# A change to a kernel

A Trainium2 kernel in Tile for eight cores. Each change is traced through the code before it is run; then its result is given, and at the end why.

## The inputs

From the reference program:

~~~python
kernel_name = 'mk_seq_postln_d1_jaxref_r4_e660eb'
~~~

The reference program's inputs, by name, type and shape, before any split over the cores:

~~~text
L0_attn_x: bfloat16 [4, 1024, 256]
L0_attn_norm_scale: bfloat16 [256]
L0_attn_w_in: bfloat16 [256, 1024]
L0_attn_conv_w: bfloat16 [4, 1, 512]
L0_attn_conv_b: bfloat16 [512]
L0_attn_A_log: bfloat16 [512, 16]
L0_attn_D: bfloat16 [512]
L0_attn_w_xproj: bfloat16 [512, 48]
L0_attn_w_dt: bfloat16 [16, 512]
L0_attn_b_dt: bfloat16 [512]
L0_attn_w_out: bfloat16 [512, 256]
L0_ffn_norm_weight: bfloat16 [256]
L0_ffn_router_w: bfloat16 [8, 256]
L0_ffn_sw1: bfloat16 [256, 1024]
L0_ffn_sb1: bfloat16 [1024]
L0_ffn_sw2: bfloat16 [1024, 256]
L0_ffn_sb2: bfloat16 [256]
L0_ffn_ew1: bfloat16 [8, 256, 1024]
L0_ffn_eb1: bfloat16 [8, 1024]
L0_ffn_ew2: bfloat16 [8, 1024, 256]
L0_ffn_eb2: bfloat16 [8, 256]
~~~

## The kernel

This version passes the check below.

~~~python
import contextlib
import concourse.tile as tile
import concourse.bass as bass
from concourse import mybir
from concourse.kernels.custom_comms.mesh import (
    tile_mesh_allgather_device,
    tile_mesh_alltoall_device,
)
BF = mybir.dt.bfloat16
F32 = mybir.dt.float32
FR = mybir.dt.float32r
A = mybir.AluOpType
F = mybir.ActivationFunctionType
AX = mybir.AxisListType
GROUPS = [list(range(8))]
T = 256
NCH = 4
NB = T // 128
EARLY = [8, 0, 1, 2, 3, 4]
LATE = [5, 6, 7]
EORDER = [8, 0, 1, 2, 3, 4, 5, 6, 7]
def input_shard_spec():
    return {
        "L0_attn_A_log": ("core_a", None),
        "L0_attn_D": ("core_a",),
        "L0_attn_b_dt": ("core_a",),
        "L0_attn_w_dt": (None, "core_a"),
    }
def kernel(tc, ins, outs):
    nc = tc.nc
    V, S, G, PE = nc.vector, nc.scalar, nc.gpsimd, nc.tensor
    P = lambda n: ins["L0_attn_" + n].ap()
    Q = lambda n: ins["L0_ffn_" + n].ap()
    out = outs[0]
    pid = nc.sync.partition_id()
    b = nc.sync.snap(pid % 4)
    h = nc.sync.snap(pid // 4)
    hoff = nc.sync.snap(h * 256)
    ooff = nc.sync.snap(256 - h * 256)
    with contextlib.ExitStack() as st:
        pool = lambda name, bufs, **k: st.enter_context(tc.tile_pool(name=name, bufs=bufs, **k))
        cst = pool("cst", 1)
        dram = pool("dram", 2, space=bass.MemoryType.DRAM)
        ps = pool("ps", 1, space=bass.MemoryType.PSUM)
        sb = pool("sb", 2)
        frcm = tc.tile_pool(name="frp", bufs=1)
        frp = frcm.__enter__()
        st.enter_context(tc.manual_schedule(engines={mybir.EngineType.Activation, mybir.EngineType.SP}))
        W = lambda shape: ps.tile(shape, F32, name="w", tag="w", bufs=5)
        dma = nc.sync.dma_start
        col = lambda ap: ap.rearrange("(k p) -> p k", p=128)
        x_sb = frp.tile([128, 8, 256], BF, name="x_sb")
        xv = P("x")[bass.ds(b, 1), :, :].rearrange("o (n p) d -> p (o n) d", p=128)
        dma(out=x_sb[:, 0:2, :], in_=xv[:, 0:2, :])
        w_in = P("w_in").rearrange("(k p) c -> p k c", p=128)
        win_sb = frp.tile([128, 2, 768], BF, name="win_sb")
        dma(out=win_sb[:, :, 0:256], in_=w_in[:, :, bass.ds(hoff, 256)])
        cw = P("conv_w").rearrange("k o c -> o k c")
        cwb = frp.tile([128, 4, 512], BF, name="cwb")
        dma(out=cwb[:, :, 0:256], in_=cw[:, :, bass.ds(hoff, 256)].broadcast_to([128, 4, 256]))
        dma(out=win_sb[:, :, 256:512], in_=w_in[:, :, bass.ds(ooff, 256)])
        dma(out=cwb[:, :, 256:512], in_=cw[:, :, bass.ds(ooff, 256)].broadcast_to([128, 4, 256]))
        ns_bf = frp.tile([128, 2], BF, name="ns_bf")
        dma(out=ns_bf[:], in_=col(P("norm_scale")))
        cb_bf = frp.tile([128, 4], BF, name="cb_bf")
        dma(out=cb_bf[:, 0:2], in_=col(P("conv_b")[bass.ds(hoff, 256)]))
        dma(out=cb_bf[:, 2:4], in_=col(P("conv_b")[bass.ds(ooff, 256)]))
        wx_bf = frp.tile([128, 4, 48], BF, name="wx_bf")
        wxp = P("w_xproj")
        dma(out=wx_bf[:, 0:2, :], in_=wxp[bass.ds(hoff, 256), :].rearrange("(k p) n -> p k n", p=128))
        dma(out=wx_bf[:, 2:4, :], in_=wxp[bass.ds(ooff, 256), :].rearrange("(k p) n -> p k n", p=128))
        wdt_bf = frp.tile([16, 256], BF, name="wdt_bf")
        dma(out=wdt_bf[:], in_=P("w_dt"))
        bdt_bf = frp.tile([128, 2], BF, name="bdt_bf")
        dma(out=bdt_bf[:], in_=col(P("b_dt")))
        alog_bf = frp.tile([128, 2, 16], BF, name="alog_bf")
        dma(out=alog_bf[:], in_=P("A_log").rearrange("(k p) n -> p k n", p=128))
        d_bf = frp.tile([128, 2], BF, name="d_bf")
        dma(out=d_bf[:], in_=col(P("D")))
        dma(out=win_sb[:, :, 512:768], in_=w_in[:, :, bass.ds(nc.sync.snap(hoff + 512), 256)])
        dma(out=x_sb[:, 2:8, :], in_=xv[:, 2:8, :])
        identf = cst.tile([128, 128], F32, name="identf")
        G.memset(identf[:], 1.0)
        G.affine_select(out=identf[:], in_=identf[:], compare_op=A.is_equal, fill=0.0, base=0, pattern=[[-1, 128]], channel_multiplier=1)
        ident = cst.tile([128, 128], FR, name="ident")
        V.tensor_copy(ident[:], identf[:])
        neghalf = cst.tile([128, 8], F32, name="neghalf")
        G.memset(neghalf[:], -0.5)
        iota8 = cst.tile([128, 8], F32, name="iota8")
        G.iota(iota8[:], pattern=[[1, 8]], base=0, channel_multiplier=0, allow_small_or_imprecise_dtypes=True)
        zero = cst.tile([128, 8], F32, name="zero")
        G.memset(zero[:], 0.0)
        def f32of(src, shape, name, eng=G, dt=F32):
            t = cst.tile(shape, dt, name=name)
            eng.tensor_copy(t[:], src[:])
            return t
        hnT = frp.tile([128, 2, 3 + 1024], FR, name="hnT")
        for k in range(2):
            G.tensor_copy(hnT[:, k, 0:3], zero[:, 0:3])
        ss = cst.tile([128, 8], F32, name="ss")
        rr = cst.tile([128, 8], F32, name="rr")
        ns = cst.tile([128, 2], F32, name="ns")
        V.tensor_copy(ns[:], ns_bf[:])
        def rms_stat(j0, j1):
            n = j1 - j0
            sq = frp.tile([128, n, 256], F32, name="sqf", bufs=1)
            V.tensor_tensor(sq[:], x_sb[:, j0:j1, :], x_sb[:, j0:j1, :], A.mult)
            V.reduce_sum(ss[:, j0:j1], sq[:], axis=AX.X)
            G.tensor_scalar(ss[:, j0:j1], ss[:, j0:j1], 1.0 / 256, 1e-5, A.mult, A.add)
            G.tensor_tensor(rr[:, j0:j1], ss[:, j0:j1], neghalf[:, 0:n], A.pow)
        def rms_apply(i, act):
            hn = frp.tile([128, 256], FR, name="hn", bufs=2)
            V.tensor_scalar(hn[:], x_sb[:, i, :], rr[:, i : i + 1], None, A.mult)
            pt = W([128, 2, 128])
            for k in range(2):
                PE.matmul(pt[:, k, :], hn[:, 128 * k : 128 * k + 128], ident[:], start=True, stop=True)
            for k in range(2):
                o = hnT[:, k, 3 + 128 * i : 3 + 128 * i + 128]
                if act:
                    S.activation(o, pt[:, k, :], F.Copy, scale=ns[:, k : k + 1])
                else:
                    V.tensor_scalar(o, pt[:, k, :], ns[:, k : k + 1], None, A.mult)
        rms_stat(0, 2)
        wk = frp.tile([128, 2, 4, 512], FR, name="wk")
        for hh in range(2):
            for k in range(2):
                sl = slice(256 * hh, 256 * hh + 256)
                for tp in range(2):
                    eng = V if k == 0 else G
                    tsl = slice(2 * tp, 2 * tp + 2)
                    eng.tensor_tensor(wk[:, k, tsl, sl], win_sb[:, k, None, sl].broadcast_to([128, 2, 256]), cwb[:, tsl, sl], A.mult)
        rms_apply(0, True)
        rms_apply(1, True)
        cb = f32of(cb_bf, [128, 4], "cb", V)
        wx = f32of(wx_bf, [128, 4, 48], "wx", V, dt=FR)
        wdt = f32of(wdt_bf, [16, 256], "wdt", V, dt=FR)
        bdt = f32of(bdt_bf, [128, 2], "bdt", V)
        an = cst.tile([128, 2, 16], F32, name="an")
        S.activation(an[:], alog_bf[:], F.Exp)
        V.tensor_scalar(an[:], an[:], -1.0, None, A.mult)
        df = f32of(d_bf, [128, 2], "df")
        diagD = cst.tile([128, 2, 128], FR, name="diagD")
        for k in range(2):
            G.tensor_scalar(diagD[:, k, :], identf[:], df[:, k : k + 1], 1.0, A.mult, A.mult)
        wres = frp.tile([128, 2, 256], FR, name="wres")
        G.tensor_copy(wres[:], win_sb[:, :, 512:768])
        carry = [[cst.tile([128, 16], F32, name=f"carry{p}{g}") for g in range(2)] for p in range(2)]
        L = {"w": {}}
        def load_expert(e, pl):
            t1 = pl.tile([128, 2, 1024], BF, name=f"w1_{e}", bufs=1)
            s1 = Q("sw1") if e == 8 else Q("ew1")[e]
            dma(out=t1[:], in_=s1.rearrange("(k p) n -> p k n", p=128))
            t2 = pl.tile([128, 8, 256], BF, name=f"w2_{e}", bufs=1)
            s2 = Q("sw2") if e == 8 else Q("ew2")[e]
            dma(out=t2[:], in_=s2.rearrange("(k p) n -> p k n", p=128))
            L["w"][e] = (t1, t2)
        ch = {j: {} for j in range(NCH)}
        def conv(j):
            c = ch[j]
            t0 = j * T
            xs = sb.tile([128, 2, T], FR, name="xs", bufs=3)
            xo = frp.tile([128, 2, T], FR, name="xo", bufs=3)
            for g in range(4):
                pc = W([128, T])
                i = 0
                for k in range(2):
                    for tap in range(4):
                        PE.matmul(pc[:], wk[:, k, tap, 128 * g : 128 * g + 128], hnT[:, k, t0 + tap : t0 + tap + T], start=i == 0, stop=i == 7)
                        i += 1
                S.activation((xs if g < 2 else xo)[:, g % 2, :], pc[:], F.Silu, bias=cb[:, g : g + 1])
            c["xs"], c["xo"] = xs, xo
        def convres(j):
            c = ch[j]
            t0 = j * T
            res = sb.tile([128, 2, T], F32, name="res", bufs=4)
            pc = W([128, 2, T])
            for g in range(2):
                for k in range(2):
                    PE.matmul(pc[:, g, :], wres[:, k, 128 * g : 128 * g + 128], hnT[:, k, t0 + 3 : t0 + 3 + T], start=k == 0, stop=k == 1)
            S.activation(res[:], pc[:], F.Silu)
            c["res"] = res
        def proj(j):
            c = ch[j]
            xg = lambda g: (c["xs"] if g < 2 else c["xo"])[:, g % 2, :]
            pp = W([48, T])
            for g in range(4):
                PE.matmul(pp[:], wx[:, g, :], xg(g), start=g == 0, stop=g == 3)
            pr = sb.tile([48, T], FR, name="pr", bufs=3)
            V.tensor_copy(pr[:], pp[:])
            pb = W([128, NB, 16])
            for tb in range(NB):
                for g in range(4):
                    PE.matmul(pb[:, tb, :], xg(g)[:, 128 * tb : 128 * tb + 128], wx[:, g, 16:32], start=g == 0, stop=g == 3)
            bT = sb.tile([128, NB, 16], F32, name="bT", bufs=4)
            V.tensor_copy(bT[:], pb[:])
            cd = dram.tile([16, T], F32, name="cd", bufs=4)
            dma(out=cd[:], in_=pr[32:48, :].bitcast(F32))
            c["pr"], c["bT"], c["cd"] = pr, bT, cd
        def delta(j):
            c = ch[j]
            pd = W([128, 2, T])
            for g in range(2):
                PE.matmul(pd[:, g, :], wdt[:, 128 * g : 128 * g + 128], c["pr"][0:16, :], start=True, stop=True)
            dl = sb.tile([128, 2, T], F32, name="dl", bufs=4)
            for g in range(2):
                S.activation(dl[:, g, :], pd[:, g, :], F.Softplus, bias=bdt[:, g : g + 1])
            c["dl"] = dl
        def ufront(j):
            c = ch[j]
            u = sb.tile([128, 2, T], FR, name="u", bufs=1)
            V.tensor_tensor(u[:], c["dl"][:], c["xs"][:].bitcast(F32), A.mult)
            uT = sb.tile([128, NB, 2, 128], FR, name="uT", bufs=2)
            pu = W([128, NB, 2, 128])
            for tb in range(NB):
                for g in range(2):
                    PE.matmul(pu[:, tb, g, :], u[:, g, 128 * tb : 128 * tb + 128], ident[:], start=True, stop=True)
            S.activation(uT[:], pu[:], F.Copy)
            c["uT"] = uT
        def mkdiag(j, n0):
            c = ch[j]
            r = []
            for tb in range(NB):
                dg = sb.tile([128, 4, 128], FR, name="dg", bufs=6)
                eng = V if j == 0 else G
                eng.tensor_tensor(dg[:], identf[:, None, :].broadcast_to([128, 4, 128]), c["bT"][:, tb, n0 : n0 + 4, None].broadcast_to([128, 4, 128]), A.mult)
                r.append(dg)
            c["dg", n0] = r
        def bcast(j, n0):
            t = sb.tile([128, 4, T], F32, name="cbc", bufs=3)
            dma(out=t[:], in_=ch[j]["cd"][n0 : n0 + 4, :][None].broadcast_to([128, 4, T]))
            ch[j]["cb", n0] = t
        NQ = 8 * NCH
        qd = lambda s: (s // 8, 4 * ((s % 8) // 2), s % 2)
        def q_exp(s):
            j, n0, g = qd(s)
            c = ch[j]
            for n in range(n0, n0 + 4):
                a = sb.tile([128, T], F32, name="a", bufs=10)
                S.activation(a[:], c["dl"][:, g, :], F.Exp, scale=an[:, g, n : n + 1])
                c["a", g, n] = a
        def q_ub(s):
            j, n0, g = qd(s)
            c = ch[j]
            if g == 0 and n0 == 0:
                c["y"] = ps.tile([128, 2, T], F32, name="y", tag="y", bufs=1)
                c["os"] = sb.tile([128, 8, 2, T // 8], FR, name="osend", bufs=1)
            ubs = []
            for m in range(2):
                ub = ps.tile([128, 2, T], F32, name="ub", tag="ub", bufs=2)
                for tb in range(NB):
                    PE.matmul(ub[:, :, 128 * tb : 128 * tb + 128], c["uT"][:, tb, g, :], c["dg", n0][tb][:, 2 * m : 2 * m + 2, :], start=True, stop=True)
                ubs.append(ub)
            c["ub"] = ubs
        def q_scan(s):
            j, n0, g = qd(s)
            c = ch[j]
            ht = sb.tile([128, 4, T], F32, name="ht", bufs=2)
            for n in range(4):
                init = 0.0 if j == 0 else carry[(j - 1) % 2][g][:, n0 + n : n0 + n + 1]
                V.tensor_tensor_scan(ht[:, n, :], c["a", g, n0 + n][:], c["ub"][n // 2][:, n % 2, :], init, A.mult, A.add)
            if j < NCH - 1:
                V.tensor_copy(carry[j % 2][g][:, n0 : n0 + 4], ht[:, :, T - 1])
            hc = sb.tile([128, 4, T], FR, name="hc", bufs=2)
            G.tensor_tensor(hc[:], ht[:], c["cb", n0][:], A.mult)
            c["hc", n0, g] = hc
        def q_sum(s):
            j, n0, g = qd(s)
            c = ch[j]
            if n0 == 0:
                PE.matmul(c["y"][:, g, :], diagD[:, g, :], c["xs"][:, g, :], start=g == 0, stop=False, skip_group_check=True)
            hc = c["hc", n0, g]
            for n in range(4):
                PE.matmul(c["y"][:, g, :], ident[:], hc[:, n, :], start=False, stop=n0 + n == 15, skip_group_check=True)
            if n0 == 12:
                V.tensor_tensor(
                    c["os"][:, :, g, :],
                    c["y"][:, g, :].rearrange("p (s i) -> p s i", s=8),
                    c["res"][:, g, :].rearrange("p (s i) -> p s i", s=8),
                    A.mult,
                )
                if g == 1:
                    recv = sb.tile([128, 2, 8, T // 8], FR, name="recv", bufs=1)
                    tile_mesh_alltoall_device(tc, recv[:], c["os"][:], "R p S g i -> S p g R i", replica_groups=GROUPS)
                    push_ffn(j, recv, s)
        def layernorm(src, dst, eps):
            lt = L["late"]
            stt = lt.tile([128, 6], F32, name="bst")
            V.bn_stats(stt[:], src[:])
            mv = lt.tile([128, 2], F32, name="bmv")
            V.bn_aggr(mv[:], stt[:])
            ve = lt.tile([128, 1], F32, name="bve")
            G.tensor_scalar(ve[:], mv[:, 1:2], 1.0, eps, A.mult, A.add)
            rs = lt.tile([128, 1], F32, name="brs")
            G.tensor_tensor(rs[:], ve[:], neghalf[:, 0:1], A.pow)
            V.tensor_scalar(dst[:], src[:], mv[:, 0:1], rs[:], A.subtract, A.mult)
        def ffn_a(s, j, recv):
            lt = L["late"]
            po = W([128, 256])
            rv = recv[:].rearrange("p g (h b) i -> p h g (b i)", h=2)
            for hh in range(2):
                for g in range(2):
                    PE.matmul(po[:], rv[:, hh, g, :], wout[:, 2 * hh + g, :], start=hh + g == 0, stop=hh + g == 2)
            y1 = lt.tile([128, 256], F32, name="y1")
            V.scalar_tensor_tensor(y1[:], x_own[:, j, :], 2.0, po[:], A.mult, A.add)
            x1 = lt.tile([128, 256], F32, name="x1")
            layernorm(y1, x1, 1e-5)
            sq = lt.tile([128, 256], F32, name="sq", bufs=1)
            V.tensor_tensor(sq[:], x1[:], x1[:], A.mult)
            sv = lt.tile([128, 1], F32, name="sv")
            V.reduce_sum(sv[:], sq[:], axis=AX.X)
            sv2 = lt.tile([128, 1], F32, name="sv2")
            G.tensor_scalar(sv2[:], sv[:], 1.0 / 256, 1e-8, A.mult, A.add)
            rs = lt.tile([128, 1], F32, name="rs2")
            G.tensor_tensor(rs[:], sv2[:], neghalf[:, 0:1], A.pow)
            nm = lt.tile([128, 256], FR, name="nm", bufs=1)
            V.tensor_scalar(nm[:], x1[:], rs[:], None, A.mult)
            s["nm"], s["x1"] = nm, x1
        def ffn_b(s):
            lt = L["late"]
            pt = W([128, 2, 128])
            for k in range(2):
                PE.matmul(pt[:, k, :], s["nm"][:, 128 * k : 128 * k + 128], ident[:], start=True, stop=True)
            nmr = lt.tile([128, 2, 128], FR, name="nmr", bufs=1)
            nmb = lt.tile([128, 2, 128], BF, name="nmb")
            for k in range(2):
                S.activation(nmr[:, k, :], pt[:, k, :], F.Copy, scale=nw[:, k : k + 1])
            G.tensor_copy(nmb[:], nmr[:].bitcast(F32))
            pl = W([128, 8])
            for k in range(2):
                PE.matmul(pl[:], nmr[:, k, :], rw[:, k, :], start=k == 0, stop=k == 1)
            lg = lt.tile([128, 8], F32, name="lg")
            V.tensor_scalar(lg[:], pl[:], -1.0, 85.0, A.mult, A.min)
            s["nmb"], s["lg"] = nmb, lg
        def ffn_c(s):
            lt = L["late"]
            ex = lt.tile([128, 8], F32, name="ex")
            S.activation(ex[:], s["lg"][:], F.Exp)
            pr1 = lt.tile([128, 8], F32, name="pr1")
            V.tensor_scalar(pr1[:], ex[:], 1.0, None, A.add)
            prb = lt.tile([128, 8], F32, name="prb")
            V.reciprocal(prb[:], pr1[:])
            m8 = lt.tile([128, 8], F32, name="m8")
            i8 = lt.tile([128, 8], mybir.dt.uint32, name="i8")
            V.max(m8[:], prb[:])
            V.max_index(i8[:], m8[:], prb[:])
            i8f = lt.tile([128, 2], F32, name="i8f")
            V.tensor_copy(i8f[:], i8[:, 0:2])
            dn = lt.tile([128, 1], F32, name="dn")
            V.tensor_scalar(dn[:], m8[:, 0:1], m8[:, 1:2], 1e-6, A.add, A.add)
            rd = lt.tile([128, 1], F32, name="rd")
            V.reciprocal(rd[:], dn[:])
            mk = lt.tile([128, 8], F32, name="mk")
            V.tensor_scalar(mk[:], iota8[:], i8f[:, 0:1], None, A.is_equal)
            mk2 = lt.tile([128, 8], F32, name="mk2")
            V.scalar_tensor_tensor(mk2[:], iota8[:], i8f[:, 1:2], mk[:], A.is_equal, A.add)
            wg = lt.tile([128, 9], F32, name="wg")
            V.scalar_tensor_tensor(wg[:, 0:8], prb[:], rd[:], mk2[:], A.mult, A.mult)
            V.memset(wg[:, 8:9], 1.0)
            wgr = lt.tile([128, 10], FR, name="wgr")
            V.tensor_copy(wgr[:, 0:9], wg[:])
            pw = W([9, 128])
            PE.matmul(pw[:], wgr[:, 0:9], ident[:], start=True, stop=True)
            wT = lt.tile([9, 128], BF, name="wT")
            V.tensor_copy(wT[:], pw[:])
            pb2 = W([128, 256])
            PE.matmul(pb2[:], wT[:], b2_bf[:], start=True, stop=True)
            acc = lt.tile([128, 256], F32, name="acc", bufs=2)
            V.tensor_tensor(acc[:], s["x1"][:], pb2[:], A.add)
            s["wg"], s["acc"] = wg, acc
        def ffn_e1(s, e):
            nmb = s["nmb"]
            w1 = L["w"][e][0]
            hT = L["late"].tile([128, 8, 128], BF, name="hT", bufs=2)
            be = 0 if e == 8 else 1 + e
            for m0 in range(0, 8, 4):
                ph = W([128, 4, 128])
                for m in range(m0, m0 + 4):
                    for k in range(2):
                        PE.matmul(ph[:, m - m0, :], w1[:, k, 128 * m : 128 * m + 128], nmb[:, k, :], start=k == 0, stop=k == 1)
                for m in range(m0, m0 + 4):
                    if m == 7:
                        V.tensor_scalar(hT[:, m, :], ph[:, m - m0, :], b1[:, be, m : m + 1], 0.0, A.add, A.max)
                    else:
                        S.activation(hT[:, m, :], ph[:, m - m0, :], F.Relu, bias=b1[:, be, m : m + 1])
            s["hT", e] = hT
        def ffn_e2(s, e):
            hT = s["hT", e]
            w2 = L["w"][e][1]
            po = W([128, 256])
            for m in range(8):
                PE.matmul(po[:], hT[:, m, :], w2[:, m, :], start=m == 0, stop=m == 7)
            acc2 = L["late"].tile([128, 256], F32, name="acc", bufs=2)
            V.scalar_tensor_tensor(acc2[:], po[:], s["wg"][:, e : e + 1], s["acc"][:], A.mult, A.add)
            s["acc"] = acc2
        def ffn_end(s, j):
            lt = L["late"]
            ob = lt.tile([128, 256], BF, name="ob")
            layernorm(s["acc"], ob, 1e-5)
            every = lt.tile([128, 8, 256], BF, name="every", bufs=1)
            tile_mesh_allgather_device(tc, every[:], ob[:], "R P F -> S P R F", replica_groups=GROUPS)
            i = T // 8
            for bb in range(4):
                dma(out=out[bb, T * j : T * j + T, :].rearrange("(r i) d -> i r d", r=8), in_=every[i * bb : i * bb + i, :, :])
        fifo = []
        def drain(now, maxn):
            n = 0
            while fifo and fifo[0][0] <= now and n < maxn:
                n += fifo.pop(0)[1]() or 0
        def push_ffn(j, recv, now):
            s = {}
            f = lambda t, fn, cost: fifo.append((t, lambda: (fn(), cost)[1]))
            f(now + 2, lambda: ffn_a(s, j, recv), 0)
            f(now + 3, lambda: ffn_b(s), 0)
            f(now + 4, lambda: ffn_c(s), 0)
            for i, e in enumerate(EORDER):
                def step(e=e, i=i):
                    ffn_e1(s, e)
                    if i:
                        ffn_e2(s, EORDER[i - 1])
                f(now + 4, step, 1)
            f(now + 4, lambda: ffn_e2(s, EORDER[-1]), 0)
            f(now + 4, lambda: ffn_end(s, j), 0)
        def late_loads():
            nonlocal x_own, wout, nw, rw, b1, b2_bf
            wout_bf = frp.tile([128, 4, 256], BF, name="wout_bf")
            dma(out=wout_bf[:], in_=P("w_out").rearrange("(k p) d -> p k d", p=128))
            x_own = cst.tile([128, NCH, 256], BF, name="x_own")
            for bb in range(4):
                dma(
                    out=x_own[32 * bb : 32 * bb + 32, :, :],
                    in_=P("x")[bb].rearrange("(j r i) d -> r i j d", j=NCH, r=8)[bass.ds(pid, 1)].rearrange("o i j d -> (o i) j d"),
                )
            nw_bf = frp.tile([128, 2], BF, name="nw_bf")
            dma(out=nw_bf[:], in_=col(Q("norm_weight")))
            rw_bf = frp.tile([128, 2, 8], BF, name="rw_bf")
            for k in range(2):
                dma(out=rw_bf[:, k, :], in_=Q("router_w")[:, 128 * k : 128 * k + 128].rearrange("e p -> p e"))
            b1_bf = frp.tile([128, 9, 8], BF, name="b1_bf")
            dma(out=b1_bf[:, 0, :], in_=Q("sb1").rearrange("(m p) -> p m", p=128))
            for e in range(8):
                dma(out=b1_bf[:, 1 + e, :], in_=Q("eb1")[e].rearrange("(m p) -> p m", p=128))
            b2_bf = cst.tile([9, 256], BF, name="b2_bf")
            dma(out=b2_bf[0:8, :], in_=Q("eb2"))
            dma(out=b2_bf[8:9, :], in_=Q("sb2")[None, :])
            wout = f32of(wout_bf, [128, 4, 256], "wout", dt=FR)
            nw = f32of(nw_bf, [128, 2], "nw")
            rw = f32of(rw_bf, [128, 2, 8], "rw", dt=FR)
            b1 = f32of(b1_bf, [128, 9, 8], "b1")
        x_own = wout = nw = rw = b1 = b2_bf = None
        conv(0)
        proj(0)
        convres(0)
        delta(0)
        ufront(0)
        mkdiag(0, 0)
        for n0 in (0, 4):
            bcast(0, n0)
        mkdiag(0, 4)
        q_ub(0)
        q_exp(0)
        q_exp(1)
        rms_stat(2, 8)
        for i in range(2, 8):
            rms_apply(i, False)
        late_loads()
        def phase_b():
            for j in range(1, NCH):
                conv(j)
                convres(j)
            for j in range(1, NCH):
                proj(j)
                delta(j)
            ufront(1)
            frcm.__exit__(None, None, None)
            L["late"] = st.enter_context(tc.tile_pool(name="late", bufs=2, reuse_waits="tile"))
        for s in range(NQ):
            j, n0, g = qd(s)
            if s + 2 < NQ:
                j2, n2, g2 = qd(s + 2)
                if g2 == 0 and n2 >= 4 or (g2 == 0 and n2 == 0):
                    if (j2, n2) not in ((0, 0), (0, 4)):
                        bcast(j2, n2)
                        mkdiag(j2, n2)
                q_exp(s + 2)
            q_scan(s)
            if s + 1 < NQ:
                q_ub(s + 1)
            if s >= 1:
                q_sum(s - 1)
            if s == 1:
                phase_b()
            if s >= 8 and s % 8 == 3 and j + 1 < NCH:
                ufront(j + 1)
            if 1 <= s <= 6:
                load_expert(EARLY[s - 1], cst)
            if 7 <= s <= 9:
                load_expert(LATE[s - 7], L["late"])
            drain(s, 2 if len(fifo) > 8 else 1)
        q_sum(NQ - 1)
        drain(10000, 10000)
~~~

## The check

Each version is built for the chip and then run in the instruction-level simulator with its race detector on. The run must end, and the outputs must be finite and agree with the reference within bounds. A version can fail by a data race, a semaphore race, a deadlock, NaN or inf, wrong values, a read of memory that it has not written, or a refusal by the build. The simulator fills memory that was never written with NaN and refuses most reads of bytes that still belong to an earlier tile. Tile gives a tile its slot at its first write; tiles of one tag take their slots in the order in which the code first writes them, while other ready work may be reordered; a deadlock over slots is found when the kernel is built.

## Change 1, to the kernel above

~~~diff
--- before.py
+++ after.py
@@ -52,6 +52,8 @@
         x_sb = frp.tile([128, 8, 256], BF, name="x_sb")
         xv = P("x")[bass.ds(b, 1), :, :].rearrange("o (n p) d -> p (o n) d", p=128)
         dma(out=x_sb[:, 0:2, :], in_=xv[:, 0:2, :])
+        ns_bf = frp.tile([128, 2], BF, name="ns_bf")
+        dma(out=ns_bf[:], in_=col(P("norm_scale")))
         w_in = P("w_in").rearrange("(k p) c -> p k c", p=128)
         win_sb = frp.tile([128, 2, 768], BF, name="win_sb")
         dma(out=win_sb[:, :, 0:256], in_=w_in[:, :, bass.ds(hoff, 256)])
@@ -60,8 +62,6 @@
         dma(out=cwb[:, :, 0:256], in_=cw[:, :, bass.ds(hoff, 256)].broadcast_to([128, 4, 256]))
         dma(out=win_sb[:, :, 256:512], in_=w_in[:, :, bass.ds(ooff, 256)])
         dma(out=cwb[:, :, 256:512], in_=cw[:, :, bass.ds(ooff, 256)].broadcast_to([128, 4, 256]))
-        ns_bf = frp.tile([128, 2], BF, name="ns_bf")
-        dma(out=ns_bf[:], in_=col(P("norm_scale")))
         cb_bf = frp.tile([128, 4], BF, name="cb_bf")
         dma(out=cb_bf[:, 0:2], in_=col(P("conv_b")[bass.ds(hoff, 256)]))
         dma(out=cb_bf[:, 2:4], in_=col(P("conv_b")[bass.ds(ooff, 256)]))
@@ -77,8 +77,8 @@
         dma(out=alog_bf[:], in_=P("A_log").rearrange("(k p) n -> p k n", p=128))
         d_bf = frp.tile([128, 2], BF, name="d_bf")
         dma(out=d_bf[:], in_=col(P("D")))
+        dma(out=x_sb[:, 2:8, :], in_=xv[:, 2:8, :])
         dma(out=win_sb[:, :, 512:768], in_=w_in[:, :, bass.ds(nc.sync.snap(hoff + 512), 256)])
-        dma(out=x_sb[:, 2:8, :], in_=xv[:, 2:8, :])
         identf = cst.tile([128, 128], F32, name="identf")
         G.memset(identf[:], 1.0)
         G.affine_select(out=identf[:], in_=identf[:], compare_op=A.is_equal, fill=0.0, base=0, pattern=[[-1, 128]], channel_multiplier=1)
@@ -103,34 +103,43 @@
         V.tensor_copy(ns[:], ns_bf[:])
         def rms_stat(j0, j1):
             n = j1 - j0
-            sq = frp.tile([128, n, 256], F32, name="sqf", bufs=1)
-            V.tensor_tensor(sq[:], x_sb[:, j0:j1, :], x_sb[:, j0:j1, :], A.mult)
-            V.reduce_sum(ss[:, j0:j1], sq[:], axis=AX.X)
+            for i in range(j0, j1):
+                junk = frp.tile([128, 256], BF, name="junk", bufs=2)
+                S.activation(junk[:], x_sb[:, i, :], F.Square, accum_out=ss[:, i : i + 1])
             G.tensor_scalar(ss[:, j0:j1], ss[:, j0:j1], 1.0 / 256, 1e-5, A.mult, A.add)
             G.tensor_tensor(rr[:, j0:j1], ss[:, j0:j1], neghalf[:, 0:n], A.pow)
-        def rms_apply(i, act):
-            hn = frp.tile([128, 256], FR, name="hn", bufs=2)
-            V.tensor_scalar(hn[:], x_sb[:, i, :], rr[:, i : i + 1], None, A.mult)
-            pt = W([128, 2, 128])
-            for k in range(2):
-                PE.matmul(pt[:, k, :], hn[:, 128 * k : 128 * k + 128], ident[:], start=True, stop=True)
-            for k in range(2):
-                o = hnT[:, k, 3 + 128 * i : 3 + 128 * i + 128]
-                if act:
-                    S.activation(o, pt[:, k, :], F.Copy, scale=ns[:, k : k + 1])
-                else:
-                    V.tensor_scalar(o, pt[:, k, :], ns[:, k : k + 1], None, A.mult)
+        def rms_apply(i0, heng, eeng):
+            pt = W([128, 2, 256])
+            for i in range(2):
+                hn = frp.tile([128, 256], FR, name="hn", bufs=2)
+                heng.tensor_scalar(hn[:], x_sb[:, i0 + i, :], rr[:, i0 + i : i0 + i + 1], 1.0, A.mult, A.mult)
+                for k in range(2):
+                    PE.matmul(pt[:, k, 128 * i : 128 * i + 128], hn[:, 128 * k : 128 * k + 128], ident[:], start=True, stop=True)
+            o = hnT[:, :, 3 + 128 * i0 : 3 + 128 * i0 + 256]
+            if eeng is S:
+                S.activation(o, pt[:], F.Copy)
+            else:
+                eeng.tensor_copy(o, pt[:])
         rms_stat(0, 2)
         wk = frp.tile([128, 2, 4, 512], FR, name="wk")
-        for hh in range(2):
-            for k in range(2):
-                sl = slice(256 * hh, 256 * hh + 256)
-                for tp in range(2):
-                    eng = V if k == 0 else G
-                    tsl = slice(2 * tp, 2 * tp + 2)
-                    eng.tensor_tensor(wk[:, k, tsl, sl], win_sb[:, k, None, sl].broadcast_to([128, 2, 256]), cwb[:, tsl, sl], A.mult)
-        rms_apply(0, True)
-        rms_apply(1, True)
+        def build_wk(hh, k, tp, eng):
+            sl = slice(256 * hh, 256 * hh + 256)
+            tsl = slice(2 * tp, 2 * tp + 2)
+            eng.tensor_tensor(wk[:, k, tsl, sl], wns[:, k, None, sl].broadcast_to([128, 2, 256]), cwb[:, tsl, sl], A.mult)
+        wns = frp.tile([128, 2, 512], F32, name="wns")
+        for k in range(2):
+            V.tensor_scalar(wns[:, k, 0:256], win_sb[:, k, 0:256], ns[:, k : k + 1], None, A.mult)
+        build_wk(0, 0, 0, V)
+        rms_apply(0, V, S)
+        build_wk(0, 1, 0, G)
+        build_wk(0, 0, 1, V)
+        build_wk(0, 1, 1, V)
+        for k in range(2):
+            V.tensor_scalar(wns[:, k, 256:512], win_sb[:, k, 256:512], ns[:, k : k + 1], None, A.mult)
+        build_wk(1, 0, 0, V)
+        build_wk(1, 1, 0, G)
+        build_wk(1, 0, 1, V)
+        build_wk(1, 1, 1, G)
         cb = f32of(cb_bf, [128, 4], "cb", V)
         wx = f32of(wx_bf, [128, 4, 48], "wx", V, dt=FR)
         wdt = f32of(wdt_bf, [16, 256], "wdt", V, dt=FR)
@@ -143,7 +152,8 @@
         for k in range(2):
             G.tensor_scalar(diagD[:, k, :], identf[:], df[:, k : k + 1], 1.0, A.mult, A.mult)
         wres = frp.tile([128, 2, 256], FR, name="wres")
-        G.tensor_copy(wres[:], win_sb[:, :, 512:768])
+        for k in range(2):
+            G.tensor_scalar(wres[:, k, :], win_sb[:, k, 512:768], ns[:, k : k + 1], 1.0, A.mult, A.mult)
         carry = [[cst.tile([128, 16], F32, name=f"carry{p}{g}") for g in range(2)] for p in range(2)]
         L = {"w": {}}
         def load_expert(e, pl):
@@ -158,8 +168,8 @@
         def conv(j):
             c = ch[j]
             t0 = j * T
-            xs = sb.tile([128, 2, T], FR, name="xs", bufs=3)
-            xo = frp.tile([128, 2, T], FR, name="xo", bufs=3)
+            xs = sb.tile([128, 2, T], FR, name="xs", bufs=2)
+            xo = frp.tile([128, 2, T], FR, name="xo", bufs=1)
             for g in range(4):
                 pc = W([128, T])
                 i = 0
@@ -172,7 +182,7 @@
         def convres(j):
             c = ch[j]
             t0 = j * T
-            res = sb.tile([128, 2, T], F32, name="res", bufs=4)
+            res = sb.tile([128, 2, T], F32, name="res", bufs=2)
             pc = W([128, 2, T])
             for g in range(2):
                 for k in range(2):
@@ -185,13 +195,13 @@
             pp = W([48, T])
             for g in range(4):
                 PE.matmul(pp[:], wx[:, g, :], xg(g), start=g == 0, stop=g == 3)
-            pr = sb.tile([48, T], FR, name="pr", bufs=3)
+            pr = sb.tile([48, T], FR, name="pr", bufs=2)
             V.tensor_copy(pr[:], pp[:])
             pb = W([128, NB, 16])
             for tb in range(NB):
                 for g in range(4):
                     PE.matmul(pb[:, tb, :], xg(g)[:, 128 * tb : 128 * tb + 128], wx[:, g, 16:32], start=g == 0, stop=g == 3)
-            bT = sb.tile([128, NB, 16], F32, name="bT", bufs=4)
+            bT = sb.tile([128, NB, 16], F32, name="bT", bufs=2)
             V.tensor_copy(bT[:], pb[:])
             cd = dram.tile([16, T], F32, name="cd", bufs=4)
             dma(out=cd[:], in_=pr[32:48, :].bitcast(F32))
@@ -201,7 +211,7 @@
             pd = W([128, 2, T])
             for g in range(2):
                 PE.matmul(pd[:, g, :], wdt[:, 128 * g : 128 * g + 128], c["pr"][0:16, :], start=True, stop=True)
-            dl = sb.tile([128, 2, T], F32, name="dl", bufs=4)
+            dl = sb.tile([128, 2, T], F32, name="dl", bufs=2)
             for g in range(2):
                 S.activation(dl[:, g, :], pd[:, g, :], F.Softplus, bias=bdt[:, g : g + 1])
             c["dl"] = dl
@@ -214,14 +224,17 @@
             for tb in range(NB):
                 for g in range(2):
                     PE.matmul(pu[:, tb, g, :], u[:, g, 128 * tb : 128 * tb + 128], ident[:], start=True, stop=True)
-            S.activation(uT[:], pu[:], F.Copy)
+            if j:
+                S.activation(uT[:], pu[:], F.Copy)
+            else:
+                V.tensor_copy(uT[:], pu[:])
             c["uT"] = uT
         def mkdiag(j, n0):
             c = ch[j]
             r = []
             for tb in range(NB):
                 dg = sb.tile([128, 4, 128], FR, name="dg", bufs=6)
-                eng = V if j == 0 else G
+                eng = V if j == 0 and n0 == 0 else G
                 eng.tensor_tensor(dg[:], identf[:, None, :].broadcast_to([128, 4, 128]), c["bT"][:, tb, n0 : n0 + 4, None].broadcast_to([128, 4, 128]), A.mult)
                 r.append(dg)
             c["dg", n0] = r
@@ -235,7 +248,7 @@
             j, n0, g = qd(s)
             c = ch[j]
             for n in range(n0, n0 + 4):
-                a = sb.tile([128, T], F32, name="a", bufs=10)
+                a = sb.tile([128, T], F32, name="a", bufs=16)
                 S.activation(a[:], c["dl"][:, g, :], F.Exp, scale=an[:, g, n : n + 1])
                 c["a", g, n] = a
         def q_ub(s):
@@ -283,7 +296,7 @@
                     tile_mesh_alltoall_device(tc, recv[:], c["os"][:], "R p S g i -> S p g R i", replica_groups=GROUPS)
                     push_ffn(j, recv, s)
         def layernorm(src, dst, eps):
-            lt = L["late"]
+            lt = sb
             stt = lt.tile([128, 6], F32, name="bst")
             V.bn_stats(stt[:], src[:])
             mv = lt.tile([128, 2], F32, name="bmv")
@@ -294,7 +307,7 @@
             G.tensor_tensor(rs[:], ve[:], neghalf[:, 0:1], A.pow)
             V.tensor_scalar(dst[:], src[:], mv[:, 0:1], rs[:], A.subtract, A.mult)
         def ffn_a(s, j, recv):
-            lt = L["late"]
+            lt = sb
             po = W([128, 256])
             rv = recv[:].rearrange("p g (h b) i -> p h g (b i)", h=2)
             for hh in range(2):
@@ -316,7 +329,7 @@
             V.tensor_scalar(nm[:], x1[:], rs[:], None, A.mult)
             s["nm"], s["x1"] = nm, x1
         def ffn_b(s):
-            lt = L["late"]
+            lt = sb
             pt = W([128, 2, 128])
             for k in range(2):
                 PE.matmul(pt[:, k, :], s["nm"][:, 128 * k : 128 * k + 128], ident[:], start=True, stop=True)
@@ -332,7 +345,7 @@
             V.tensor_scalar(lg[:], pl[:], -1.0, 85.0, A.mult, A.min)
             s["nmb"], s["lg"] = nmb, lg
         def ffn_c(s):
-            lt = L["late"]
+            lt = sb
             ex = lt.tile([128, 8], F32, name="ex")
             S.activation(ex[:], s["lg"][:], F.Exp)
             pr1 = lt.tile([128, 8], F32, name="pr1")
@@ -370,18 +383,22 @@
         def ffn_e1(s, e):
             nmb = s["nmb"]
             w1 = L["w"][e][0]
-            hT = L["late"].tile([128, 8, 128], BF, name="hT", bufs=2)
-            be = 0 if e == 8 else 1 + e
+            s["ph", e] = []
             for m0 in range(0, 8, 4):
                 ph = W([128, 4, 128])
                 for m in range(m0, m0 + 4):
                     for k in range(2):
                         PE.matmul(ph[:, m - m0, :], w1[:, k, 128 * m : 128 * m + 128], nmb[:, k, :], start=k == 0, stop=k == 1)
-                for m in range(m0, m0 + 4):
-                    if m == 7:
-                        V.tensor_scalar(hT[:, m, :], ph[:, m - m0, :], b1[:, be, m : m + 1], 0.0, A.add, A.max)
-                    else:
-                        S.activation(hT[:, m, :], ph[:, m - m0, :], F.Relu, bias=b1[:, be, m : m + 1])
+                s["ph", e].append(ph)
+        def ffn_relu(s, e, nd):
+            hT = sb.tile([128, 8, 128], BF, name="hT", bufs=2)
+            be = 0 if e == 8 else 1 + e
+            for m in range(8):
+                p = s["ph", e][m // 4][:, m % 4, :]
+                if m % 4 >= 4 - (nd + 1 - m // 4) // 2:
+                    V.tensor_scalar(hT[:, m, :], p, b1[:, be, m : m + 1], 0.0, A.add, A.max)
+                else:
+                    S.activation(hT[:, m, :], p, F.Relu, bias=b1[:, be, m : m + 1])
             s["hT", e] = hT
         def ffn_e2(s, e):
             hT = s["hT", e]
@@ -389,37 +406,38 @@
             po = W([128, 256])
             for m in range(8):
                 PE.matmul(po[:], hT[:, m, :], w2[:, m, :], start=m == 0, stop=m == 7)
-            acc2 = L["late"].tile([128, 256], F32, name="acc", bufs=2)
+            acc2 = sb.tile([128, 256], F32, name="acc", bufs=2)
             V.scalar_tensor_tensor(acc2[:], po[:], s["wg"][:, e : e + 1], s["acc"][:], A.mult, A.add)
             s["acc"] = acc2
         def ffn_end(s, j):
-            lt = L["late"]
+            lt = sb
             ob = lt.tile([128, 256], BF, name="ob")
             layernorm(s["acc"], ob, 1e-5)
             every = lt.tile([128, 8, 256], BF, name="every", bufs=1)
             tile_mesh_allgather_device(tc, every[:], ob[:], "R P F -> S P R F", replica_groups=GROUPS)
+            s["every"] = every
+        def ffn_out(s, j):
             i = T // 8
             for bb in range(4):
-                dma(out=out[bb, T * j : T * j + T, :].rearrange("(r i) d -> i r d", r=8), in_=every[i * bb : i * bb + i, :, :])
+                dma(out=out[bb, T * j : T * j + T, :].rearrange("(r i) d -> i r d", r=8), in_=s["every"][i * bb : i * bb + i, :, :])
+        chain = []
         fifo = []
-        def drain(now, maxn):
-            n = 0
-            while fifo and fifo[0][0] <= now and n < maxn:
-                n += fifo.pop(0)[1]() or 0
+        def run_chain(now):
+            while chain and chain[0][0] <= now:
+                chain.pop(0)[1]()
         def push_ffn(j, recv, now):
             s = {}
-            f = lambda t, fn, cost: fifo.append((t, lambda: (fn(), cost)[1]))
-            f(now + 2, lambda: ffn_a(s, j, recv), 0)
-            f(now + 3, lambda: ffn_b(s), 0)
-            f(now + 4, lambda: ffn_c(s), 0)
+            f = lambda t, fn: chain.append((now + t, fn))
+            f(2, lambda: ffn_a(s, j, recv))
+            f(4, lambda: ffn_b(s))
+            f(5, lambda: ffn_c(s))
             for i, e in enumerate(EORDER):
-                def step(e=e, i=i):
-                    ffn_e1(s, e)
-                    if i:
-                        ffn_e2(s, EORDER[i - 1])
-                f(now + 4, step, 1)
-            f(now + 4, lambda: ffn_e2(s, EORDER[-1]), 0)
-            f(now + 4, lambda: ffn_end(s, j), 0)
+                fifo.append((now + 6, s, e, EORDER[i - 1] if i else None, j))
+        def fin(s, j, now):
+            ffn_e2(s, EORDER[-1])
+            ffn_end(s, j)
+            chain.append((now + 3, lambda: ffn_out(s, j)))
+            chain.sort(key=lambda c: c[0])
         def late_loads():
             nonlocal x_own, wout, nw, rw, b1, b2_bf
             wout_bf = frp.tile([128, 4, 256], BF, name="wout_bf")
@@ -449,52 +467,75 @@
         x_own = wout = nw = rw = b1 = b2_bf = None
         conv(0)
         proj(0)
-        convres(0)
         delta(0)
+        rms_stat(2, 8)
+        q_exp(0)
         ufront(0)
         mkdiag(0, 0)
-        for n0 in (0, 4):
-            bcast(0, n0)
+        bcast(0, 0)
         mkdiag(0, 4)
         q_ub(0)
-        q_exp(0)
         q_exp(1)
-        rms_stat(2, 8)
-        for i in range(2, 8):
-            rms_apply(i, False)
+        q_exp(2)
+        bcast(0, 4)
+        for i in (2, 4, 6):
+            rms_apply(i, G, V)
         late_loads()
-        def phase_b():
-            for j in range(1, NCH):
-                conv(j)
-                convres(j)
-            for j in range(1, NCH):
-                proj(j)
-                delta(j)
-            ufront(1)
-            frcm.__exit__(None, None, None)
-            L["late"] = st.enter_context(tc.tile_pool(name="late", bufs=2, reuse_waits="tile"))
+        def phase_b(j):
+            conv(j)
+            convres(j)
+            proj(j)
+            delta(j)
+        PB = {3: 1, 8: 2, 13: 3}
         for s in range(NQ):
             j, n0, g = qd(s)
+            run_chain(s)
+            steps = []
+            if fifo and fifo[0][0] <= s:
+                steps.append(fifo.pop(0))
+                ffn_e1(steps[0][1], steps[0][2])
             if s + 2 < NQ:
                 j2, n2, g2 = qd(s + 2)
-                if g2 == 0 and n2 >= 4 or (g2 == 0 and n2 == 0):
-                    if (j2, n2) not in ((0, 0), (0, 4)):
-                        bcast(j2, n2)
-                        mkdiag(j2, n2)
-                q_exp(s + 2)
+                if g2 == 0 and (j2, n2) not in ((0, 0), (0, 4)):
+                    bcast(j2, n2)
+                    mkdiag(j2, n2)
+            if s + 3 < NQ:
+                q_exp(s + 3)
+            for _, fs, e, pe, fj in steps:
+                ffn_relu(fs, e, 2)
             q_scan(s)
             if s + 1 < NQ:
                 q_ub(s + 1)
             if s >= 1:
                 q_sum(s - 1)
-            if s == 1:
-                phase_b()
-            if s >= 8 and s % 8 == 3 and j + 1 < NCH:
+            for _, fs, e, pe, fj in steps:
+                if pe is not None:
+                    ffn_e2(fs, pe)
+                if e == EORDER[-1]:
+                    fin(fs, fj, s)
+            if s in PB:
+                phase_b(PB[s])
+                if PB[s] == 3:
+                    frcm.__exit__(None, None, None)
+                    L["late"] = st.enter_context(tc.tile_pool(name="late", bufs=1, reuse_waits="tile"))
+                    for e in LATE:
+                        load_expert(e, L["late"])
+            if s == 0:
+                convres(0)
+                for e in EARLY:
+                    load_expert(e, cst)
+            if s % 8 == 5 and j + 1 < NCH:
                 ufront(j + 1)
-            if 1 <= s <= 6:
-                load_expert(EARLY[s - 1], cst)
-            if 7 <= s <= 9:
-                load_expert(LATE[s - 7], L["late"])
-            drain(s, 2 if len(fifo) > 8 else 1)
         q_sum(NQ - 1)
-        drain(10000, 10000)
+        now = NQ
+        while fifo or chain:
+            run_chain(now)
+            if fifo and fifo[0][0] <= now:
+                _, fs, e, pe, fj = fifo.pop(0)
+                ffn_e1(fs, e)
+                ffn_relu(fs, e, 4)
+                if pe is not None:
+                    ffn_e2(fs, pe)
+                if e == EORDER[-1]:
+                    fin(fs, fj, now)
+            now += 1
~~~

### Trace

1. The diff, hunk by hunk.
- `ns_bf` load moved up; `x_sb[:, 2:8]` and the last `win_sb` load swapped.
- `rms_stat`: ACT Square with `accum_out` into `ss`; `sqf` removed, `junk` (BF, bufs 2) added.
- `rms_apply`: one W tile per two blocks; the norm scale moves to `wns`, `wk`, `wres`. New tile `wns`.
- bufs: xs 3→2, xo 3→1, res 4→2, pr 3→2, bT 4→2, dl 4→2, a 10→16.
- `ufront` and `mkdiag` change engines.
- All `ffn_*` tiles and `hT` move from `late` to `sb`.
- `ffn_e1` is split, giving `ffn_relu`; `ffn_out` is delayed; `drain` becomes `chain` plus `fifo`.
- `phase_b(j)` runs at s = 3, 8, 13; `frp` closes at 13; `q_exp` runs three ahead; expert loads move.

2. Norm scale. Does folding `ns` into the weights keep the values? `hnT` rows are the d index (partition p, block k), and `wns[:, k, ..]` and `wres[:, k, :]` are scaled by `ns[:, k : k + 1]` on that same index. Algebraically equal. `ns` is written by `V.tensor_copy(ns[:], ns_bf[:])` before either use. `wns[:, :, 0:256]` is written before `build_wk(0, ..)`, and 256:512 before `build_wk(1, ..)`. All eight (hh, k, tp) combinations occur. Closed.

3. `rms_apply(i0, ..)`: `pt` is [128,2,256] fp32 = 2048 bytes, one bank. The four matmuls with `start=True` write disjoint columns and none accumulates, so clearing bits loses no data. The G variant reads only `x_sb` and `rr` in SBUF; evacuation is on S or V. The accumulator result goes to fp32 `ss`, one column each. Closed.

4. `ffn_relu`, nd=2: m//4=0 gives (3)//2=1, so m%4>=3 goes to V; m//4=1 gives (2)//2=1, the same. nd=4 gives 2 and 2. All eight m are written and `ph` index m//4 is right.

5. Tag `a`: 12 tiles before the loop and 16 after `q_exp(3)` at s=0. `q_exp(s+3)` reuses the tiles of `q_scan(s-1)`. Fits 16.

6. `dl`: `delta(2)` at s=8 needs dl0, last read by `q_exp(7)` at s=4. `delta(3)` at s=13 needs dl1, last read by `q_exp(15)` at s=12. `bT3` needs bT1, last read by `mkdiag(1,12)` at s=12. `xs3` needs xs1, last read by `q_sum(9)` at s=10. These close.

7. `res`: res3 is written on ACT at s=13 but res1 is read in `q_sum(14)` and `q_sum(15)`, traced later. Is there a cycle? Those need exps 14 and 15 (s=11, 12), `uT` of j=1 (s=5) and `cbc` (1,12) (s=12), all ahead on ACT and SP. PE, V and G are not in `manual_schedule(engines={...Activation, ...SP})`, so their work may overtake. It stalls ACT but does not close a cycle.

8. PSUM: w 5 + ub 2 + y 1 = 8 banks, unchanged.

9. Space. The ffn tiles formerly reused the `frp` region; now they lie in `sb` beside a live `frp`. Bytes per partition, each tile padded to 32:
- cst: identf, ident 1024; neghalf, iota8, zero, ss, rr, ns, cb 224; wx 768; wdt 1024; bdt 32; an 128; df 32; diagD 1024; carry 256; six experts 49152; x_own 2048; b2_bf 512; wout 4096; nw 32; rw 64; b1 288. Total 60704.
- sb, scan part: xs 4096, res 4096, pr 2048, bT 256, dl 4096, u 2048, uT 4096, dg 12288, cbc 12288, a 16384, osend 2048, ht 8192, hc 8192, recv 2048. Total 82176.
- sb, ffn part: bst, bmv, bve, brs 256; y1, x1 4096; sq 1024; sv, sv2, rs2 192; nm 1024; nmr 1024; nmb 1024; eleven 8-column or smaller tiles 704; wg, wgr 256; wT 512; acc 2048; hT 4096; ob 1024; every 4096. Total 21376.
- frp: x_sb 4096, win_sb 3072, cwb 4096, ns_bf and cb_bf 64, wx_bf 384, wdt_bf 512, bdt, alog, d 128, hnT 8224, junk 1024, hn 2048, wk 16384, wns 4096, wres 2048, xo 2048, wout_bf 2048, nw_bf, rw_bf, b1_bf 224. Total 50496.
Sum: 60704 + 103552 + 50496 = 214752. The Trainium skill's SBUF page gives 224 KiB less 16 KiB of descriptor scratch, about 208 KiB = 212992. The sum exceeds that by 1760 bytes.

10. Does the same count let the passing code through? Its sb is 82176 + 2048 (xs) + 4096 (res) + 1024 (pr) + 256 (bT) + 4096 (dl) - 6144 (a) = 87552. Its frp is 50496 - 1024 - 4096 - 2048 + 6144 (sqf) + 6144 (xo) = 55616. Total 203872, under the limit. So the count agrees with the constants of the passing code. Dropping the padding of the small tiles saves less than 1760 bytes.

11. Tag `acc`, bufs=2, now with interleaved chunks. `q_sum(7)` pushes with now=7: `ffn_c` at 12, experts at s=13..21, `ffn_e2` from s=14. `q_sum(15)` pushes with now=15: `ffn_c` at 20, by `run_chain(s)` at the top of the trip. Tiles of j=0: A0 at 12, A1..A6 at s=14..19. At s=20 `ffn_c` of j=1 writes B0 into A5's slot; then `ffn_e2` of j=0 must write A7. The slots hold A6 and B0. A6 is read by the very instruction that writes A7 (`s["acc"][:]`), and B0 is freed only by B1, which comes after A7 in tag order. Neither slot can be freed: a cycle over slots, on every schedule. The old `drain` popped one `fifo` strictly in order, so no two chunks overlapped there.

12. `late` after s=13: three experts, 24576 bytes inside the 50496 freed by `frp`. With `reuse_waits="tile"` each load follows the last reads of the `frp` tiles on its own bytes. Closed.

13. Weighing. Two faults stand. The slot cycle in `acc` is certain, but it is found only as slots are handed out, deep in the schedule. The three pools `cst`, `sb` and `frp` are all open from the start and need 1760 bytes more than the roughly 208 KiB available, so placing the pools should be refused before the schedule reaches s=20. The margin is small and the limit is stated as approximate; if the pools do fit, the deadlock in `acc` is what the build reports. The forecast is a refusal for space, with the deadlock as the second reading.

Verdict before the run: the build refuses it (chance of passing: 3 in 100).

### Result

The version was refused by the build.

~~~text
ValueError: Not enough space for pool "frp" with 49.3125 kb per partition, max_allocated=0 in MemoryType.SB. There was 47.4375 kb per partition left
Pool allocated at kernel.py:54
~~~

## Trying a fix

Step 9 found this fault: its `frp` count of 50496 bytes is the message's 49.3125 kb. The 47.4375 kb left are 48576 bytes, so 1920 must be freed. Step 12 found the slot cycle in `acc`, which this refusal hides. Single `y1` and `x1` slots cure the space; updating `x1` in place cures the cycle.

~~~diff
--- before.py
+++ after.py
@@ -314,7 +314,7 @@
                 for g in range(2):
                     PE.matmul(po[:], rv[:, hh, g, :], wout[:, 2 * hh + g, :], start=hh + g == 0, stop=hh + g == 2)
-            y1 = lt.tile([128, 256], F32, name="y1")
+            y1 = lt.tile([128, 256], F32, name="y1", bufs=1)
             V.scalar_tensor_tensor(y1[:], x_own[:, j, :], 2.0, po[:], A.mult, A.add)
-            x1 = lt.tile([128, 256], F32, name="x1")
+            x1 = lt.tile([128, 256], F32, name="x1", bufs=1)
             layernorm(y1, x1, 1e-5)
             sq = lt.tile([128, 256], F32, name="sq", bufs=1)
@@ -378,7 +378,6 @@
             pb2 = W([128, 256])
             PE.matmul(pb2[:], wT[:], b2_bf[:], start=True, stop=True)
-            acc = lt.tile([128, 256], F32, name="acc", bufs=2)
-            V.tensor_tensor(acc[:], s["x1"][:], pb2[:], A.add)
-            s["wg"], s["acc"] = wg, acc
+            V.tensor_tensor(s["x1"][:], s["x1"][:], pb2[:], A.add)
+            s["wg"], s["acc"] = wg, s["x1"]
         def ffn_e1(s, e):
             nmb = s["nmb"]
~~~

The single slots free 2048 bytes, 128 more than needed. `x1` of chunk 0 is last read at s=14, before chunk 1 writes it at s=17. Tag `acc` then holds only the results of `ffn_e2`, whose chunks do not interleave. `wg` and `nmb` overlap across two chunks and have two slots. The risks are the thin margin, if a collective needs SBUF while `frp` is open, and a fault that the refusal hid in the new ACT order. Chance of passing: 75 in 100.

The patched version passed the check.

The pass confirms that 2048 bytes freed in `sb` let the pools fit, 128 above the need; nothing was run on a chip. The patch cures the shortage for the check. It gives up the second slots of `y1` and `x1`. The in-place hunk was not tested alone, so the `acc` cycle stays argued, not proven. The cause's "Step 12 found the slot cycle in `acc`" is wrong: step 11 did; step 12 is about `late`.

## Why change 1 failed

The deciding rule is the message's: pools open at the same time lie side by side and together must fit in a partition. Before the change the `ffn_*` tiles were in `late`, opened only after `frcm.__exit__`, so they reused the bytes of `frp`. The SBUF page of the Trainium skill gives about 208 KiB, which agrees with the message to within 160 bytes of the printed tiles' count.

On a chip. The build refuses this version, so no program exists and nothing reaches a chip.

The trace in hindsight. The forecast was right. Steps 9 and 10 decided it: the recount of `frp` holds to the byte, and the old kernel's 203872 also stands.

Step 9, "exceeds that by 1760 bytes": the message gives 50496 − 48576 = 1920. The printed tiles of `cst` and `sb` sum to 164256, which with the 48576 left makes 212832. That is 160 bytes short of 212992, and nothing printed says what accounts for them.

The result settles the doubt in step 13 whether the pools might fit. It leaves step 11's slot cycle in `acc` open: no run had it without the shortage. Its trips recount correctly, with `ffn_c` of the second chunk at s=20 before the eighth `acc` tile of the first. The patched version lacks it, since `ffn_c` there adds into `x1` in place and takes no `acc` tile.

To carry over. When tiles move from a pool opened after another has closed into one that is open throughout, add up in bytes all pools alive together, and check the method against the total of the passing kernel.
